# A change to a kernel

A Trainium2 kernel in raw Bass. Each change is traced through the code before it is run; then its result is given, and at the end why.

## The inputs

The reference program's inputs, by name, type and shape:

~~~text
x: float32 [16, 256, 512]
ctx_1024: float32 [16, 256, 512]
g_xattn: float32 [1]
g_ffn: float32 [1]
L0_xattn_Wq: float32 [512, 512]
L0_xattn_Wkv: float32 [512, 1024]
L0_ffn_gate_w: float32 [512, 8]
L0_ffn_gate_b: float32 [8]
L0_ffn_w1: float32 [8, 512, 512]
L0_ffn_b1: float32 [8, 512]
L0_ffn_w2: float32 [8, 512, 512]
L0_ffn_b2: float32 [8, 512]
L0_ffn_w3: float32 [8, 512, 512]
L0_ffn_b3: float32 [8, 512]
~~~

## The kernel

This version passes the check below. Parts that the changes do not touch are left out, as marked.

~~~python
from contextlib import ExitStack
import numpy as np
import concourse.bass as bass
from concourse import mybir
F32 = mybir.dt.float32
F32R = mybir.dt.float32r
I32 = mybir.dt.int32
U32 = mybir.dt.uint32
ALU = mybir.AluOpType
ACT = mybir.ActivationFunctionType
AX_X = mybir.AxisListType.X
P = 128
B, S, D, E = 16, 256, 512, 8
TOK = B * S
TOPK = 2
DC = D // P
RC = S // P
TILE = 256
TH = TILE // P
NT_MIN = TOK * TOPK // TILE
NT = NT_MIN + E - 1
REGION = TOK
NSLOT = E * REGION
EPS = 1e-5
SCALE = 1.0 / float(np.sqrt(D))
def need(eng, sem, value):
    if not isinstance(value, int) or value > 0:
        eng.wait_ge(sem, value)
def exists(m, count):
    return not isinstance(m, int) or 0 <= m < count
def pipeline(eng, body, first, loop_first, loop_end, end):
    for i in range(first, loop_first):
        body(i)
    with eng.Fori(loop_first, loop_end) as i:
        body(i)
    for i in range(loop_end, end):
        body(i)
BATCHES = (-2, 3, B - 3, B + 2)
AHEAD = 4
def tile_pipeline(eng, body, tiles):
    for j in range(-AHEAD, 2):
        body(j, AHEAD + 1)
    with eng.Fori(2, tiles - AHEAD) as j:
        body(j, AHEAD + 1)
    for left in range(AHEAD, 0, -1):
        body(tiles - left, left)
def has_tile(j, ahead, left):
    return ahead < left and (not isinstance(j, int) or j + ahead >= 0)
def flamingo_block(nc, x, ctx_t, g_xattn, g_ffn, wq_t, wk_t, wv, gate_w, gate_b,
                   w1, w2, w3, b1, b2, b3, out, xn2_dram, slot_tok, slot_w):
    x_v = x.rearrange("b (c p) d -> b p c d", p=P)
    out_v = out.rearrange("b (c p) d -> b p c d", p=P)
# ... lines 53 to 55 left out
    with ExitStack() as ctx:
        def sem(name):
            return ctx.enter_context(nc.semaphore(name))
        def alloc(stack, name, shape, dt):
            return stack.enter_context(nc.sbuf_tensor(name, shape, dt))
# ... lines 61 to 63 left out
        tg_attn = alloc(ctx, "tg_attn", [P, 1], F32)
        tg_ffn = alloc(ctx, "tg_ffn", [P, 1], F32)
        g_raw = alloc(ctx, "g_raw", [P, 2], F32)
        iota_i = alloc(ctx, "iota_i", [P, E], I32)
        ebase_i = alloc(ctx, "ebase_i", [P, E], I32)
        jidx_i = alloc(ctx, "jidx_i", [P, NT], I32)
        iota_e = alloc(ctx, "iota_e", [P, E], F32)
# ... lines 71 to 79 left out
        with ExitStack() as tmp:
            alloc(tmp, "x_head_room", [P, 2 * RC * D], F32)
            wq_raw = alloc(tmp, "wq_raw", [P, DC, D], F32)
            wk_raw = alloc(tmp, "wk_raw", [P, DC, D], F32)
            wv_raw = alloc(tmp, "wv_raw", [P, DC, D], F32)
            wq_hi = alloc(tmp, "wq_hi", [P, DC, D], F32R)
            wq_lo = alloc(tmp, "wq_lo", [P, DC, D], F32R)
            wk_hi = alloc(tmp, "wk_hi", [P, DC, D], F32R)
            wk_lo = alloc(tmp, "wk_lo", [P, DC, D], F32R)
        x_all = alloc(ctx, "x_all", [P, B, RC, D], F32)
        with ExitStack() as ph:
# ... lines 91 to 94 left out
            c_raw = alloc(ph, "c_raw", [P, DC, S], F32)
            c_hi = alloc(ph, "c_hi", [P, DC, S], F32R)
            c_lo = alloc(ph, "c_lo", [P, DC, S], F32R)
            xn = alloc(ph, "xn", [P, RC, D], F32)
            xt_hi = alloc(ph, "xt_hi", [P, DC, S], F32R)
            xt_lo = alloc(ph, "xt_lo", [P, DC, S], F32R)
            qa_hi = alloc(ph, "qa_hi", [P, DC, S], F32R)
# ... lines 102 to 180 left out
        bank = [ctx.enter_context(nc.psum_tensor(f"bank{n}", [P, 512], F32)) for n in range(8)]
        bS = bank[0]
        bQ = [bank[1], bank[2]]
        bV = [bank[3], bank[4]]
        bG = [bank[5], bank[6]]
# ... lines 186 to 189 left out
        R_LOGIT = bR[0:E, 0:S]
        R_IND = bR[0:2 * E, 0:S]
        R_PROB = bR[:, 256:256 + RC * E]
        R_RANK = bR[:, 288:288 + RC * E]
        R_TOT = bR[:, 304:304 + RC * E]
# ... lines 195 to 201 left out
        s_wq_in = [sem(f"s_wq_in{n}") for n in range(DC)]
        s_wk_in = [sem(f"s_wk_in{n}") for n in range(DC)]
        s_wv_in = sem("s_wv_in")
        s_wq_hi, s_wk_hi, s_wv_hi, s_gw_hi = sem("s_wq_hi"), sem("s_wk_hi"), sem("s_wv_hi"), sem("s_gw_hi")
        s_wq_lo, s_wk_lo, s_wv_lo, s_gw_lo = sem("s_wq_lo"), sem("s_wk_lo"), sem("s_wv_lo"), sem("s_gw_lo")
        a_mm, a_his, a_los = sem("a_mm"), sem("a_his"), sem("a_los")
        x_in, c_in = sem("x_in"), sem("c_in")
        ln1_stat, ln1_small, xn_ready = sem("ln1_stat"), sem("ln1_small"), sem("xn_ready")
        ln2_stat, ln2_small, xn2_ready = sem("ln2_stat"), sem("ln2_small"), sem("xn2_ready")
        c_his, c_los = sem("c_his"), sem("c_los")
        tx_done, xt_his, xt_los = sem("tx_done"), sem("xt_his"), sem("xt_los")
        qa_done, qa_his, qa_los = sem("qa_done"), sem("qa_his"), sem("qa_los")
        sc_done, nbias_ready, exp_done = sem("sc_done"), sem("nbias_ready"), sem("exp_done")
        tp_done, pt_his, pt_los = sem("tp_done"), sem("pt_his"), sem("pt_los")
        v_done, v_his, v_los = sem("v_done"), sem("v_his"), sem("v_los")
        pv_done, coef_ready, x2_done, xn2_out = sem("pv_done"), sem("coef_ready"), sem("x2_done"), sem("xn2_out")
        tg_done, gt_his, gt_los = sem("tg_done"), sem("gt_his"), sem("gt_los")
# ... lines 219 to 237 left out
        NTOP, NSTEP, NTAB = 9, 9, 15
        waited = {name: sem(f"waited_{name}") for name in ("sp", "act", "pool", "dve", "pe")}
        def wait_alone(eng, name):
            eng.sem_inc(waited[name], 1)
        def tiles_in_use(eng):
            eng.wait_ge(table_step, NTAB)
            return eng.value_load(extra[0:1, 0:1], min_val=0, max_val=NT - NT_MIN) + NT_MIN
        block = ctx.enter_context(nc.Block())
        @block.sync
        def _(sp):
# ... lines 248 to 250 left out
            sp.dma_start(x_all[:, 0], x_v[0]).then_inc(x_in, 16)
            sp.dma_start(g_raw[:, 0:1], g_xattn.rearrange("(a n) -> a n", a=1).broadcast_to([P, 1])).then_inc(s_small, 16)
            sp.dma_start(g_raw[:, 1:2], g_ffn.rearrange("(a n) -> a n", a=1).broadcast_to([P, 1])).then_inc(s_small, 16)
            sp.dma_start(gw_raw[:], gate_w).then_inc(s_small, 16)
            sp.dma_start(gb[:], gate_b.rearrange("(e n) -> e n", n=1)).then_inc(s_small, 16)
            sp.dma_start(wv_raw[:], wv).then_inc(s_wv_in, 16)
            sp.wait_ge(s_zero, 1)
            sp.dma_start(slot_tok.rearrange("(p n) a -> p (n a)", p=P), zeros[:].bitcast(U32)).then_inc(s_zero_dma, 16)
            sp.dma_start(slot_w.rearrange("(p n) a -> p (n a)", p=P), zeros[:]).then_inc(s_zero_dma, 16)
            def batch(b):
                if exists(b + 1, B):
                    need(sp, c_los, b + 1)
                    sp.dma_start(c_raw[:], ctx_t[b + 1] if isinstance(b, int) else
                                 ctx_t[bass.ds(b + 1, 1)].rearrange("a p c s -> (a p) c s")).then_inc(c_in, 16)
                if exists(b + 3, B):
                    need(sp, x_in, (b + 3) * 16)
                    if isinstance(b, int) and b + 3 == 2:
                        sp.wait_ge(a_mm, DC)
                        sp.wait_ge(s_wv_lo, 1)
                    sp.dma_start(x_all[:, bass.ds(b + 3, 1)], x_v[bass.ds(b + 3, 1)].rearrange("a p c d -> p a c d")
                                 ).then_inc(x_in, 16)
                if exists(b - 1, B):
                    need(sp, xn2_ready, RC * b)
                    sp.dma_start(xn2_v[bass.ds(b - 1, 1)].rearrange("a p c d -> p a c d"),
                                 xn2[:].rearrange("p (a c) d -> p a c d", a=1)).then_inc(xn2_out, 16)
            pipeline(sp, batch, *BATCHES)
            tiles = tiles_in_use(sp)
            def load_w(n, m):
                need(sp, w_los[n], m)
                wait_alone(sp, "sp")
                e = sp.value_load(table[0:1, bass.ds(m, 1), 0:1], min_val=0, max_val=E - 1)
                sp.dma_start(w_raw[n][:], w_dram[n][bass.ds(e, 1)].rearrange("a p c d -> (a p) c d")
                             ).then_inc(w_in[n], 16)
            def load_b(n, m):
                wait_alone(sp, "sp")
                e = sp.value_load(table[0:1, bass.ds(m, 1), 0:1], min_val=0, max_val=E - 1)
                sp.dma_start(bias[n][:], b_dram[n][bass.ds(e, 1)].rearrange("a p c -> (a p) c")
                             ).then_inc(b_in[n], 16)
# ... lines 289 to 294 left out
            def tile(j, left):
                if has_tile(j, 1, left):
                    if not isinstance(j, int) or j + 1 > 0:
                        load_w(2, j + 1)
                    need(sp, relu_done[1], DC * (j + 1))
                    load_b(1, j + 1)
                if has_tile(j, 2, left):
                    if not isinstance(j, int) or j + 2 > 0:
                        load_w(1, j + 2)
                    need(sp, relu_done[0], DC * (j + 2))
                    load_b(0, j + 2)
                if has_tile(j, 3, left):
                    if not isinstance(j, int) or j + 3 > 0:
                        load_w(0, j + 3)
                if has_tile(j, 1, left):
                    need(sp, part_done, j + 1)
                    load_b(2, j + 1)
                    wait_alone(sp, "sp")
                    r = sp.value_load(table[0:1, bass.ds(j + 1, 1), 1:2], min_val=0, max_val=NSLOT - TILE)
                    sp.dma_start(wb[:], slot_w[bass.ds(r, TILE)].rearrange("n a -> a n").broadcast_to([P, TILE])
                                 ).then_inc(wb_in, 16)
                if has_tile(j, 4, left) and (not isinstance(j, int) or j + 4 > 0):
                    load_idx(j + 4)
# ... lines 318 to 331 left out
        def _(pool):
# ... lines 333 to 345 left out
            pool.iota(jidx_i[:], pattern=[[1, NT]], base=0, channel_multiplier=0).then_inc(s_iota, 1)
            pool.iota(tokall[:], pattern=[[P, B * RC]], base=0, channel_multiplier=1).then_inc(s_iota, 1)
            pool.wait_ge(s_pool_const, 5)
            def small_ln(mv, rn, done, m):
                wait_alone(pool, "pool")
                pool.tensor_scalar(rn[:, 0, :], mv[:, :, 1], EPS, None, ALU.add).then_inc(done, 1)
                pool.tensor_scalar(rn[:, 2, :], mv[:, :, 0], -1.0, None, ALU.mult).then_inc(done, 1)
                pool.wait_ge(done, 4 * m + 2)
                pool.tensor_tensor(rn[:, 1, :], rn[:, 0, :], mhalf[:], ALU.pow).then_inc(done, 1)
                pool.wait_ge(done, 4 * m + 3)
                pool.tensor_tensor(rn[:, 3, :], rn[:, 2, :], rn[:, 1, :], ALU.mult).then_inc(done, 1)
            def batch(b):
                if exists(b + 2, B):
                    need(pool, ln1_stat, RC * (b + 3))
                    need(pool, xn_ready, RC * (b + 2))
                    small_ln(mv1, rn1, ln1_small, b + 2)
                if exists(b - 2, B):
                    need(pool, slot_step, NSTEP * (b - 1))
                    if isinstance(b, int) and b == 2:
                        pool.wait_ge(s_zero_dma, 32)
                    wait_alone(pool, "pool")
                    for n in range(RC * TOPK):
                        pool.indirect_dma_start(slot_tok, bass.IndirectOffsetOnAxis(ap=slot_u[:, n:n + 1], axis=0),
                                                tok_u[:, n // TOPK:n // TOPK + 1], None).then_inc(tok_sent, 16)
                    for n in range(RC * TOPK):
                        pool.indirect_dma_start(slot_w, bass.IndirectOffsetOnAxis(ap=slot_u[:, n:n + 1], axis=0),
                                                w_out[:, n:n + 1], None).then_inc(w_sent, 16)
                if exists(b + 1, B):
                    need(pool, c_his, b + 2)
                    pool.tensor_tensor(c_lo[:], c_raw[:], c_hi[:].bitcast(F32), ALU.subtract).then_inc(c_los, 1)
                if exists(b, B):
                    need(pool, ln2_stat, RC * (b + 1))
                    need(pool, xn2_ready, RC * b)
                    small_ln(mv2, rn2, ln2_small, b)
            pipeline(pool, batch, *BATCHES)
            pool.wait_ge(xn2_out, 16 * B)
            def tile(j, left):
                if has_tile(j, 0, left):
                    for k in range(2):
                        pool.wait_ge(h_his[1], 2 * j + k + 1)
                        pool.tensor_tensor(h_lo[1][:, 2 * k:2 * k + 2], h[1][:, 2 * k:2 * k + 2],
                                           h_hi[1][:, 2 * k:2 * k + 2].bitcast(F32), ALU.subtract).then_inc(h_los[1], 1)
                if has_tile(j, 1, left):
                    for k in range(2):
                        pool.wait_ge(h_his[0], 2 * (j + 1) + k + 1)
                        pool.tensor_tensor(h_lo[0][:, 2 * k:2 * k + 2], h[0][:, 2 * k:2 * k + 2],
                                           h_hi[0][:, 2 * k:2 * k + 2].bitcast(F32), ALU.subtract).then_inc(h_los[0], 1)
                if has_tile(j, 3, left):
                    need(pool, idx_in, 16 * (j + 4))
                    need(pool, te_done, 2 * (j + 3))
                    wait_alone(pool, "pool")
                    for t in range(TH):
                        pool.indirect_dma_start(xg[:, t], None, xn2_dram,
                                                bass.IndirectOffsetOnAxis(ap=idx[:, t:t + 1], axis=0)
                                                ).then_inc(gathered, 16)
# ... lines 401 to 406 left out
        def _(act):
            def batch(b):
                if exists(b, B):
                    need(act, nbias_ready, 2 * (b + 1))
                    need(act, tp_done, b)
                    for c in range(RC):
                        act.activation(pexp[:, c], bS[:, c * S:(c + 1) * S], ACT.Exp, bias=nbias[:, c:c + 1],
                                       scale=SCALE, accum_out=ssum[:, c:c + 1]).then_inc(exp_done, 1)
                if exists(b + 1, B):
                    for k in range(2):
                        need(act, tx_done, 2 * (b + 1) + k + 1)
                        need(act, qa_done, 2 * (b + 1))
                        act.activation(xt_hi[:, 2 * k:2 * k + 2], bQ[k][:].rearrange("p (c s) -> p c s", c=2),
                                       ACT.Copy).then_inc(xt_his, 1)
                if exists(b + 2, B):
                    need(act, ln1_small, 4 * (b + 3))
                    need(act, tx_done, 2 * (b + 2))
                    for c in range(RC):
                        act.activation(xn[:, c], x_all[:, bass.ds(b + 2, 1), c].rearrange("p a d -> p (a d)"),
                                       ACT.Identity, bias=rn1[:, 3, c:c + 1], scale=rn1[:, 1, c:c + 1]
                                       ).then_inc(xn_ready, 1)
                if exists(b, B):
                    need(act, pv_done, 2 * b)
                    for k in range(RC):
                        need(act, v_done, 2 * b + k + 1)
                        act.activation(v_hi[:, k], bV[k][:], ACT.Copy).then_inc(v_his, 1)
                    need(act, tp_done, b + 1)
                    act.activation(pt_hi[:], bS[:].rearrange("p (c s) -> p c s", c=RC), ACT.Copy).then_inc(pt_his, 1)
                if exists(b - 1, B):
                    need(act, gate_done, b - 1)
                    for k in range(2):
                        need(act, tg_done, 2 * (b - 1) + k + 1)
                        act.activation(gt_hi[:, 2 * k:2 * k + 2], bG[k][:].rearrange("p (c s) -> p c s", c=2),
                                       ACT.Copy).then_inc(gt_his, 1)
                if exists(b + 1, B):
                    need(act, c_in, 16 * (b + 2))
                    need(act, v_done, 2 * (b + 1))
                    act.activation(c_hi[:], c_raw[:], ACT.Copy).then_inc(c_his, 1)
                    need(act, sc_done, b + 1)
                    for k in range(2):
                        need(act, qa_done, 2 * (b + 1) + k + 1)
                        act.activation(qa_hi[:, 2 * k:2 * k + 2], bQ[k][:].rearrange("p (c s) -> p c s", c=2),
                                       ACT.Copy).then_inc(qa_his, 1)
                if exists(b - 1, B):
                    need(act, gmax_ready, 2 * b)
                    act.activation(gexp[:], logit[:], ACT.Exp, bias=gmax[:, 1:2], accum_out=gsum[:, 0:1]
                                   ).then_inc(gexp_done, 1)
                if exists(b, B):
                    need(act, ln2_small, 4 * (b + 1))
                    need(act, tg_done, 2 * b)
                    need(act, xn2_out, 16 * b)
                    for c in range(RC):
                        act.activation(xn2[:, c], x_all[:, bass.ds(b, 1), c].rearrange("p a d -> p (a d)"),
                                       ACT.Identity, bias=rn2[:, 3, c:c + 1], scale=rn2[:, 1, c:c + 1]
                                       ).then_inc(xn2_ready, 1)
            for n in range(DC):
                act.wait_ge(s_wq_in[n], 16)
                act.activation(wq_hi[:, n], wq_raw[:, n], ACT.Copy).then_inc(s_wq_hi, 1)
            batch(-2)
            act.wait_ge(s_wv_in, 16)
            act.activation(wv_hi[:], wv_raw[:], ACT.Copy).then_inc(s_wv_hi, 1)
            for n in range(DC):
                act.wait_ge(a_mm, n + 1)
                act.activation(a_hi[:, n], bA[n][:], ACT.Copy).then_inc(a_his, 1)
            act.wait_ge(s_small, 64)
            act.activation(tg_attn[:], g_raw[:, 0:1], ACT.Tanh).then_inc(s_tanh, 1)
            act.activation(tg_ffn[:], g_raw[:, 1:2], ACT.Tanh).then_inc(s_tanh, 1)
            act.activation(gw_hi[:], gw_raw[:], ACT.Copy).then_inc(s_gw_hi, 1)
            pipeline(act, batch, -1, *BATCHES[1:])
            def split_w(n, m):
                act.wait_ge(w_in[n], 16 * (m + 1))
                need(act, l_done[n], 2 * m)
                act.activation(w_hi[n][:], w_raw[n][:], ACT.Copy).then_inc(w_his[n], 1)
            def relu(n, m):
                act.wait_ge(b_in[n], 16 * (m + 1))
# ... lines 482 to 487 left out
            def tile(j, left):
                if has_tile(j, 0, left):
                    split_w(2, j)
                    relu(1, j)
                if has_tile(j, 1, left):
                    split_w(1, j + 1)
                    relu(0, j + 1)
                if has_tile(j, 2, left):
                    split_w(0, j + 2)
                    need(act, l_done[0], 2 * (j + 2))
                    for k in range(2):
                        act.wait_ge(te_done, 2 * (j + 2) + k + 1)
                        act.activation(et_hi[:, 2 * k:2 * k + 2], bT[k][:].rearrange("p (c s) -> p c s", c=2),
                                       ACT.Copy).then_inc(et_his, 1)
# ... lines 502 to 507 left out
        def _(dve):
# ... lines 509 to 514 left out
            def stats(src_batch, st, mv, done, step_sem_base):
                wait_alone(dve, "dve")
                for c in range(RC):
                    dve.bn_stats(st[:, c], x_all[:, bass.ds(src_batch, 1), c].rearrange("p a d -> p (a d)")
                                 ).then_inc(bn_step, 1)
                dve.wait_ge(bn_step, step_sem_base + RC)
                wait_alone(dve, "dve")
                for c in range(RC):
                    dve.bn_aggr(mv[:, c], st[:, c]).then_inc(done, 1)
            def low(dst, src, hi, done):
                dve.tensor_tensor(dst, src, hi.bitcast(F32), ALU.subtract).then_inc(done, 1)
            def two(bk):
                return bk[:].rearrange("p (c s) -> p c s", c=2)
            def batch(b):
                if exists(b, B):
                    need(dve, sc_done, b + 1)
                    dve.tensor_reduce(smax[:], bS[:].rearrange("p (c s) -> p c s", c=RC), AX_X, ALU.max
                                      ).then_inc(nbias_ready, 1)
                    dve.wait_ge(nbias_ready, 2 * b + 1)
                    dve.tensor_scalar(nbias[:], smax[:], -SCALE, None, ALU.mult).then_inc(nbias_ready, 1)
                if exists(b + 2, B):
                    need(dve, x_in, 16 * (b + 3))
                    need(dve, ln1_small, 4 * (b + 2))
                    stats(b + 2, st1, mv1, ln1_stat, bn_before(b + 2, True))
                if exists(b + 1, B):
                    for k in range(2):
                        need(dve, xt_his, 2 * (b + 1) + k + 1)
                        low(xt_lo[:, 2 * k:2 * k + 2], two(bQ[k]), xt_hi[:, 2 * k:2 * k + 2], xt_los)
                if exists(b - 2, B):
                    m = b - 2
                    need(dve, rank_done, m + 1)
                    dve.tensor_copy(ind16[:, bass.ds(m * S, S)], R_IND).then_inc(slot_step, 1)
                    dve.tensor_tensor(base[:, 1], base[:, 0], R_TOT[:, 0:E], ALU.add).then_inc(slot_step, 1)
                    dve.wait_ge(slot_step, NSTEP * m + 2)
                    dve.tensor_tensor(full[:].rearrange("p c e -> p (c e)"), R_RANK,
# ... lines 550 to 559 left out
                    dve.tensor_copy(slot_u[:], pos[:].rearrange("p c k -> p (c k)")).then_inc(slot_step, 1)
                    dve.tensor_copy(tok_u[:], tokall[:, bass.ds(m * RC, RC)]).then_inc(slot_step, 1)
                    dve.tensor_copy(w_out[:].rearrange("p (c k) -> p c k", c=RC), top[:, :, 0:TOPK]
                                    ).then_inc(slot_step, 1)
                if exists(b, B):
                    for k in range(RC):
                        need(dve, v_his, 2 * b + k + 1)
                        low(v_lo[:, k], bV[k][:], v_hi[:, k], v_los)
                    need(dve, pt_his, b + 1)
                    low(pt_lo[:], two(bS), pt_hi[:], pt_los)
                if exists(b - 1, B):
                    for k in range(2):
                        need(dve, gt_his, 2 * (b - 1) + k + 1)
                        low(gt_lo[:, 2 * k:2 * k + 2], two(bG[k]), gt_hi[:, 2 * k:2 * k + 2], gt_los)
                if exists(b + 1, B):
                    for k in range(2):
                        need(dve, qa_his, 2 * (b + 1) + k + 1)
# ... lines 577 to 603 left out
                if exists(b - 1, B):
# ... lines 605 to 623 left out
                    for r in range(2):
                        dve.tensor_tensor(ind2[:, :, r], oh[:, :, 0], oh[:, :, 1], ALU.add).then_inc(top_step, 1)
            def bn_before(m, first_norm):
                if first_norm:
                    seconds = m - 2 if not isinstance(m, int) else max(0, m - 2)
                    return RC * (m + seconds)
                firsts = m + 3 if not isinstance(m, int) else min(B, m + 3)
                return RC * (m + firsts)
            for n in range(DC):
                dve.wait_ge(s_wk_in[n], 16)
                dve.tensor_copy(wk_hi[:, n], wk_raw[:, n]).then_inc(s_wk_hi, 1)
                dve.wait_ge(s_wq_hi, n + 1)
                low(wq_lo[:, n], wq_raw[:, n], wq_hi[:, n], s_wq_lo)
                dve.wait_ge(s_wk_hi, n + 1)
                low(wk_lo[:, n], wk_raw[:, n], wk_hi[:, n], s_wk_lo)
            batch(-2)
            dve.wait_ge(s_wv_hi, 1)
            low(wv_lo[:], wv_raw[:], wv_hi[:], s_wv_lo)
            for n in range(DC):
                dve.wait_ge(a_his, n + 1)
                low(a_lo[:, n], bA[n][:], a_hi[:, n], a_los)
            dve.wait_ge(s_gw_hi, 1)
            low(gw_lo[:], gw_raw[:], gw_hi[:], s_gw_lo)
            dve.wait_ge(s_tanh, 2)
            pipeline(dve, batch, -1, *BATCHES[1:])
            step = [0]
            def link(ins):
                step[0] += 1
                ins.then_inc(table_step, 1)
                dve.wait_ge(table_step, step[0])
# ... lines 654 to 675 left out
            def split_w(n, m):
                dve.wait_ge(w_his[n], m + 1)
                low(w_lo[n][:], w_raw[n][:], w_hi[n][:], w_los[n])
            def h_high(n, m):
                need(dve, l_done[n + 1], 2 * m)
                for k in range(2):
                    dve.wait_ge(relu_done[n], DC * m + 2 * k + 2)
                    dve.tensor_copy(h_hi[n][:, 2 * k:2 * k + 2], h[n][:, 2 * k:2 * k + 2]).then_inc(h_his[n], 1)
            def tile(j, left):
                if has_tile(j, 0, left):
                    split_w(2, j)
                    h_high(1, j)
                if has_tile(j, 1, left):
                    split_w(1, j + 1)
                    h_high(0, j + 1)
                if has_tile(j, 2, left):
                    split_w(0, j + 2)
                    for k in range(2):
                        dve.wait_ge(et_his, 2 * (j + 2) + k + 1)
                        low(et_lo[:, 2 * k:2 * k + 2], two(bT[k]), et_hi[:, 2 * k:2 * k + 2], et_los)
                if has_tile(j, 0, left):
                    dve.wait_ge(b_in[2], 16 * (j + 1))
                    dve.wait_ge(wb_in, 16 * (j + 1))
                    dve.tensor_scalar(nb3[:], bias[2][:], -1.0, None, ALU.mult).then_inc(wsum_step, 1)
                    dve.tensor_reduce(wsum[:], wb[:], AX_X, ALU.add).then_inc(wsum_step, 1)
                    dve.wait_ge(wsum_step, 2 * j + 2)
                    for oc in range(DC):
                        if oc % 2 == 0:
                            dve.wait_ge(l_done[2], 2 * j + oc // 2 + 1)
                        z = bL[2][oc // 2][:, (oc % 2) * TILE:(oc % 2 + 1) * TILE]
                        dve.scalar_tensor_tensor(out=junk[:].rearrange("p (h t) -> p h t", h=TH),
                                                 in0=z.rearrange("p (h t) -> p h t", h=TH), scalar=nb3[:, oc:oc + 1],
                                                 in1=wb[:].rearrange("p (t h) -> p h t", h=TH),
                                                 op0=ALU.max, op1=ALU.mult,
                                                 accum_out=acc[:, oc:oc + 1]).then_inc(tail_small, 1)
                        dve.wait_ge(tail_small, DC * j + oc + 1)
                    dve.scalar_tensor_tensor(out=vparts[:, bass.ds(j, 1)].rearrange("p a c -> p (a c)"),
                                             in0=bias[2][:], scalar=wsum[:, 0:1], in1=acc[:],
                                             op0=ALU.mult, op1=ALU.add).then_inc(part_done, 1)
# ... lines 715 to 717 left out
            def vlink(ins):
                vstep[0] += 1
                ins.then_inc(v_step, 1)
                dve.wait_ge(v_step, vstep[0])
# ... lines 722 to 741 left out
        def _(pe):
            def split_product(out_ap, left, right, done=None):
                n = len(left[0])
                for i in range(n):
                    lh, ll, rh, rl = left[0][i], left[1][i], right[0][i], right[1][i]
                    pe.matmul(out_ap, lh, rh, start=(i == 0), stop=False)
                    pe.matmul(out_ap, lh, rl, start=False, stop=False)
                    last = pe.matmul(out_ap, ll, rh, start=False, stop=(i == n - 1))
                if done is not None:
                    last.then_inc(done, 1)
            def cols(hi, lo, a, width):
                return ([hi[:, c, a:a + width] for c in range(hi.shape[1])],
                        [lo[:, c, a:a + width] for c in range(lo.shape[1])])
            def transpose_rows(src, banks, done):
                for dc in range(DC):
                    for c in range(RC):
                        last = pe.transpose(banks[dc // 2][:, (dc % 2) * S + c * P:(dc % 2) * S + (c + 1) * P],
                                            src[:, c, dc * P:(dc + 1) * P], ident[:])
                    if dc % 2 == 1:
                        last.then_inc(done, 1)
# ... lines 762 to 775 left out
            def batch(b):
                if exists(b, B):
                    need(pe, qa_los, 2 * (b + 1))
                    need(pe, c_los, b + 1)
                    need(pe, pt_los, b)
                    for c in range(RC):
                        split_product(bS[:, c * S:(c + 1) * S], cols(qa_hi, qa_lo, c * P, P), cols(c_hi, c_lo, 0, S),
                                      sc_done if c == RC - 1 else None)
                if exists(b + 1, B):
                    need(pe, xn_ready, RC * (b + 2))
                    need(pe, qa_los, 2 * (b + 1))
                    transpose_rows(xn, bQ, tx_done)
                if exists(b - 2, B):
                    need(pe, top_step, NTOP * (b - 1))
                    ind = ind2[:, :, 0]
                    pe.matmul(R_RANK, tri[:], ind, start=True, stop=True)
                    pe.matmul(R_TOT, ones[:], ind, start=True, stop=True)
                    for c in range(RC):
                        last = pe.transpose(bR[0:2 * E, c * P:(c + 1) * P],
                                            ind2[:, c].rearrange("p r e -> p (r e)"), ident[:])
                    last.then_inc(rank_done, 1)
                if exists(b, B):
                    need(pe, x2_done, 2 * b)
                    for c in range(RC):
                        split_product(bV[c][:], cols(c_hi, c_lo, c * P, P), cols(wv_hi, wv_lo, 0, D), v_done)
                    need(pe, exp_done, RC * (b + 1))
                    for k in range(RC):
                        for c in range(RC):
                            last = pe.transpose(bS[:, k * S + c * P:k * S + (c + 1) * P],
                                                pexp[:, c, k * P:(k + 1) * P], ident[:])
                    last.then_inc(tp_done, 1)
                if exists(b - 1, B):
                    need(pe, xn2_ready, RC * b)
                    need(pe, gt_los, 2 * (b - 1))
                    transpose_rows(xn2, bG, tg_done)
                if exists(b + 1, B):
                    need(pe, xt_los, 2 * (b + 2))
                    for n in range(DC):
                        split_product(bQ[n // 2][:, (n % 2) * S:(n % 2 + 1) * S], cols(a_hi, a_lo, n * P, P),
                                      cols(xt_hi, xt_lo, 0, S), qa_done if n % 2 == 1 else None)
                if exists(b - 1, B):
                    need(pe, gt_los, 2 * b)
                    need(pe, slot_step, NSTEP * (b - 2) + 4)
                    split_product(R_LOGIT, cols(gw_hi, gw_lo, 0, E), cols(gt_hi, gt_lo, 0, S), gate_done)
                if exists(b, B):
                    need(pe, pt_los, b + 1)
                    need(pe, v_los, 2 * (b + 1))
                    for c in range(RC):
                        split_product(bV[c][:], cols(pt_hi, pt_lo, c * P, P), cols(v_hi, v_lo, 0, D), pv_done)
                if exists(b - 1, B):
                    need(pe, probs_ready, b)
                    wait_alone(pe, "pe")
                    for c in range(RC):
                        last = pe.transpose(R_PROB[:, c * E:(c + 1) * E], probs[:, c * P:(c + 1) * P],
                                            ident[0:E, 0:E])
                    last.then_inc(pt8_done, 1)
            pipeline(pe, batch, *BATCHES)
            def layer(n, m, src_hi, src_lo):
                for oc in range(DC):
                    split_product(bL[n][oc // 2][:, (oc % 2) * TILE:(oc % 2 + 1) * TILE],
                                  cols(w_hi[n], w_lo[n], oc * P, P), cols(src_hi, src_lo, 0, TILE),
                                  l_done[n] if oc % 2 == 1 else None)
            def tile(j, left):
                if has_tile(j, 0, left):
                    need(pe, w_los[1], j + 1)
                    need(pe, h_los[0], 2 * (j + 1))
                    need(pe, relu_done[1], DC * j)
                    layer(1, j, h_hi[0], h_lo[0])
                if has_tile(j, 1, left):
                    need(pe, w_los[0], j + 2)
                    need(pe, et_los, 2 * (j + 2))
                    need(pe, relu_done[0], DC * (j + 1))
                    layer(0, j + 1, et_hi, et_lo)
                if has_tile(j, 2, left):
                    need(pe, gathered, 16 * TH * (j + 3))
                    need(pe, et_los, 2 * (j + 2))
                    transpose_rows(xg, bT, te_done)
                if has_tile(j, 0, left):
                    need(pe, w_los[2], j + 1)
                    need(pe, h_los[1], 2 * (j + 1))
                    need(pe, part_done, j)
                    layer(2, j, h_hi[1], h_lo[1])
# ... lines 858 to 871 left out
def _chunks(a):
    lead = a.shape[:-2]
    a = a.reshape(*lead, a.shape[-2] // P, P, a.shape[-1])
    return np.ascontiguousarray(np.swapaxes(a, -3, -2))
def kernel(x, ctx_1024, g_xattn, g_ffn, L0_xattn_Wq, L0_xattn_Wkv, L0_ffn_gate_w, L0_ffn_gate_b,
# ... lines 877 to 879 left out
    wkv = np.asarray(L0_xattn_Wkv)
    arrays = {
        "x": np.ascontiguousarray(x),
        "ctx_t": _chunks(np.swapaxes(np.asarray(ctx_1024), 1, 2)),
        "g_xattn": np.ascontiguousarray(g_xattn),
        "g_ffn": np.ascontiguousarray(g_ffn),
        "wq_t": _chunks(np.asarray(L0_xattn_Wq).T),
# ... lines 887 to 898 left out
    args = [nc.dram_tensor(f"in_{k}", a.shape, F32, kind="ExternalInput").ap() for k, a in arrays.items()]
    out = nc.dram_tensor("out", (B, S, D), F32, kind="ExternalOutput").ap()
    xn2_dram = nc.dram_tensor("xn2_dram", (TOK, D), F32).ap()
    slot_tok = nc.dram_tensor("slot_tok", (NSLOT, 1), U32).ap()
    slot_w = nc.dram_tensor("slot_w", (NSLOT, 1), F32).ap()
# ... lines 904 to 907 left out
~~~

## The check

Each version is built for the chip and then run in the instruction-level simulator with its race detector on. The run must end, and the outputs must be finite and agree with the reference within bounds. A version can fail by a data race, a semaphore race, a deadlock, NaN or inf, wrong values, a read of memory that it has not written, or a refusal by the build. The simulator fills memory that was never written with NaN and refuses most reads of bytes that still belong to an earlier tile.

## Change 1, to the kernel above

~~~diff
--- before.py
+++ after.py
@@ -35,7 +35,7 @@
         body(i)
     for i in range(loop_end, end):
         body(i)
-BATCHES = (-2, 3, B - 3, B + 2)
+BATCHES = (-1, 3, B - 3, B + 2)
 AHEAD = 4
 def tile_pipeline(eng, body, tiles):
     for j in range(-AHEAD, 2):
@@ -46,7 +46,7 @@
         body(tiles - left, left)
 def has_tile(j, ahead, left):
     return ahead < left and (not isinstance(j, int) or j + ahead >= 0)
-def flamingo_block(nc, x, ctx_t, g_xattn, g_ffn, wq_t, wk_t, wv, gate_w, gate_b,
+def flamingo_block(nc, x, x_t, ctx_t, g_xattn, g_ffn, wq_t, wk_t, wv, gate_w, gate_b,
                    w1, w2, w3, b1, b2, b3, out, xn2_dram, slot_tok, slot_w):
     x_v = x.rearrange("b (c p) d -> b p c d", p=P)
     out_v = out.rearrange("b (c p) d -> b p c d", p=P)
@@ -64,6 +64,7 @@
         tg_attn = alloc(ctx, "tg_attn", [P, 1], F32)
         tg_ffn = alloc(ctx, "tg_ffn", [P, 1], F32)
         g_raw = alloc(ctx, "g_raw", [P, 2], F32)
+        wq_mean = alloc(ctx, "wq_mean", [P, DC, 2], F32)
         iota_i = alloc(ctx, "iota_i", [P, E], I32)
         ebase_i = alloc(ctx, "ebase_i", [P, E], I32)
         jidx_i = alloc(ctx, "jidx_i", [P, NT], I32)
@@ -95,7 +96,7 @@
             c_raw = alloc(ph, "c_raw", [P, DC, S], F32)
             c_hi = alloc(ph, "c_hi", [P, DC, S], F32R)
             c_lo = alloc(ph, "c_lo", [P, DC, S], F32R)
-            xn = alloc(ph, "xn", [P, RC, D], F32)
+            xt_raw = alloc(ph, "xt_raw", [P, DC, S], F32)
             xt_hi = alloc(ph, "xt_hi", [P, DC, S], F32R)
             xt_lo = alloc(ph, "xt_lo", [P, DC, S], F32R)
             qa_hi = alloc(ph, "qa_hi", [P, DC, S], F32R)
@@ -206,10 +207,11 @@
         s_wq_lo, s_wk_lo, s_wv_lo, s_gw_lo = sem("s_wq_lo"), sem("s_wk_lo"), sem("s_wv_lo"), sem("s_gw_lo")
         a_mm, a_his, a_los = sem("a_mm"), sem("a_his"), sem("a_los")
         x_in, c_in = sem("x_in"), sem("c_in")
-        ln1_stat, ln1_small, xn_ready = sem("ln1_stat"), sem("ln1_small"), sem("xn_ready")
+        ln1_stat, ln1_small, xt_in = sem("ln1_stat"), sem("ln1_small"), sem("xt_in")
+        s_wq_sum, s_wq_mean, s_wq_c = sem("s_wq_sum"), sem("s_wq_mean"), sem("s_wq_c")
         ln2_stat, ln2_small, xn2_ready = sem("ln2_stat"), sem("ln2_small"), sem("xn2_ready")
         c_his, c_los = sem("c_his"), sem("c_los")
-        tx_done, xt_his, xt_los = sem("tx_done"), sem("xt_his"), sem("xt_los")
+        xt_his, xt_los = sem("xt_his"), sem("xt_los")
         qa_done, qa_his, qa_los = sem("qa_done"), sem("qa_his"), sem("qa_los")
         sc_done, nbias_ready, exp_done = sem("sc_done"), sem("nbias_ready"), sem("exp_done")
         tp_done, pt_his, pt_los = sem("tp_done"), sem("pt_his"), sem("pt_los")
@@ -257,6 +259,7 @@
             sp.wait_ge(s_zero, 1)
             sp.dma_start(slot_tok.rearrange("(p n) a -> p (n a)", p=P), zeros[:].bitcast(U32)).then_inc(s_zero_dma, 16)
             sp.dma_start(slot_w.rearrange("(p n) a -> p (n a)", p=P), zeros[:]).then_inc(s_zero_dma, 16)
+            sp.dma_start(xt_raw[:], x_t[0]).then_inc(xt_in, 16)
             def batch(b):
                 if exists(b + 1, B):
                     need(sp, c_los, b + 1)
@@ -273,6 +276,11 @@
                     need(sp, xn2_ready, RC * b)
                     sp.dma_start(xn2_v[bass.ds(b - 1, 1)].rearrange("a p c d -> p a c d"),
                                  xn2[:].rearrange("p (a c) d -> p a c d", a=1)).then_inc(xn2_out, 16)
+                if exists(b + 2, B) and not (isinstance(b, int) and b + 2 == 0):
+                    need(sp, xt_los, b + 2)
+                    sp.dma_start(xt_raw[:], x_t[b + 2] if isinstance(b, int) else
+                                 x_t[bass.ds(b + 2, 1)].rearrange("a p c s -> (a p) c s")).then_inc(xt_in, 16)
+            batch(-2)
             pipeline(sp, batch, *BATCHES)
             tiles = tiles_in_use(sp)
             def load_w(n, m):
@@ -346,19 +354,23 @@
             pool.iota(jidx_i[:], pattern=[[1, NT]], base=0, channel_multiplier=0).then_inc(s_iota, 1)
             pool.iota(tokall[:], pattern=[[P, B * RC]], base=0, channel_multiplier=1).then_inc(s_iota, 1)
             pool.wait_ge(s_pool_const, 5)
-            def small_ln(mv, rn, done, m):
+            def inverse_deviation(mv, rn, done, m):
                 wait_alone(pool, "pool")
                 pool.tensor_scalar(rn[:, 0, :], mv[:, :, 1], EPS, None, ALU.add).then_inc(done, 1)
-                pool.tensor_scalar(rn[:, 2, :], mv[:, :, 0], -1.0, None, ALU.mult).then_inc(done, 1)
+                pool.wait_ge(done, 4 * m + 1)
+                pool.tensor_tensor(rn[:, 1, :], rn[:, 0, :], mhalf[:], ALU.pow).then_inc(done, 1)
                 pool.wait_ge(done, 4 * m + 2)
-                pool.tensor_tensor(rn[:, 1, :], rn[:, 0, :], mhalf[:], ALU.pow).then_inc(done, 1)
-                pool.wait_ge(done, 4 * m + 3)
-                pool.tensor_tensor(rn[:, 3, :], rn[:, 2, :], rn[:, 1, :], ALU.mult).then_inc(done, 1)
+                wait_alone(pool, "pool")
             def batch(b):
-                if exists(b + 2, B):
-                    need(pool, ln1_stat, RC * (b + 3))
-                    need(pool, xn_ready, RC * (b + 2))
-                    small_ln(mv1, rn1, ln1_small, b + 2)
+                if exists(b + 1, B):
+                    need(pool, ln1_stat, RC * (b + 2))
+                    need(pool, exp_done, RC * (b + 1))
+                    inverse_deviation(mv1, rn1, ln1_small, b + 1)
+                    pool.tensor_scalar(rn1[:, 2, :], rn1[:, 1, :], SCALE, None, ALU.mult).then_inc(ln1_small, 1)
+                    pool.tensor_scalar(rn1[:, 3, :], rn1[:, 1, :], -SCALE, None, ALU.mult).then_inc(ln1_small, 1)
+                if exists(b + 1, B):
+                    need(pool, c_his, b + 2)
+                    pool.tensor_tensor(c_lo[:], c_raw[:], c_hi[:].bitcast(F32), ALU.subtract).then_inc(c_los, 1)
                 if exists(b - 2, B):
                     need(pool, slot_step, NSTEP * (b - 1))
                     if isinstance(b, int) and b == 2:
@@ -370,13 +382,13 @@
                     for n in range(RC * TOPK):
                         pool.indirect_dma_start(slot_w, bass.IndirectOffsetOnAxis(ap=slot_u[:, n:n + 1], axis=0),
                                                 w_out[:, n:n + 1], None).then_inc(w_sent, 16)
-                if exists(b + 1, B):
-                    need(pool, c_his, b + 2)
-                    pool.tensor_tensor(c_lo[:], c_raw[:], c_hi[:].bitcast(F32), ALU.subtract).then_inc(c_los, 1)
                 if exists(b, B):
                     need(pool, ln2_stat, RC * (b + 1))
                     need(pool, xn2_ready, RC * b)
-                    small_ln(mv2, rn2, ln2_small, b)
+                    inverse_deviation(mv2, rn2, ln2_small, b)
+                    pool.tensor_scalar(rn2[:, 2, :], mv2[:, :, 0], -1.0, None, ALU.mult).then_inc(ln2_small, 1)
+                    pool.wait_ge(ln2_small, 4 * b + 3)
+                    pool.tensor_tensor(rn2[:, 3, :], rn2[:, 2, :], rn2[:, 1, :], ALU.mult).then_inc(ln2_small, 1)
             pipeline(pool, batch, *BATCHES)
             pool.wait_ge(xn2_out, 16 * B)
             def tile(j, left):
@@ -411,25 +423,21 @@
                     need(act, tp_done, b)
                     for c in range(RC):
                         act.activation(pexp[:, c], bS[:, c * S:(c + 1) * S], ACT.Exp, bias=nbias[:, c:c + 1],
-                                       scale=SCALE, accum_out=ssum[:, c:c + 1]).then_inc(exp_done, 1)
+                                       scale=rn1[:, 2, c:c + 1], accum_out=ssum[:, c:c + 1]).then_inc(exp_done, 1)
                 if exists(b + 1, B):
-                    for k in range(2):
-                        need(act, tx_done, 2 * (b + 1) + k + 1)
-                        need(act, qa_done, 2 * (b + 1))
-                        act.activation(xt_hi[:, 2 * k:2 * k + 2], bQ[k][:].rearrange("p (c s) -> p c s", c=2),
-                                       ACT.Copy).then_inc(xt_his, 1)
-                if exists(b + 2, B):
-                    need(act, ln1_small, 4 * (b + 3))
-                    need(act, tx_done, 2 * (b + 2))
-                    for c in range(RC):
-                        act.activation(xn[:, c], x_all[:, bass.ds(b + 2, 1), c].rearrange("p a d -> p (a d)"),
-                                       ACT.Identity, bias=rn1[:, 3, c:c + 1], scale=rn1[:, 1, c:c + 1]
-                                       ).then_inc(xn_ready, 1)
+                    act.wait_ge(xt_in, 16 * (b + 2))
+                    need(act, qa_done, 2 * (b + 1))
+                    act.activation(xt_hi[:], xt_raw[:], ACT.Copy).then_inc(xt_his, 1)
                 if exists(b, B):
                     need(act, pv_done, 2 * b)
                     for k in range(RC):
                         need(act, v_done, 2 * b + k + 1)
                         act.activation(v_hi[:, k], bV[k][:], ACT.Copy).then_inc(v_his, 1)
+                if exists(b + 1, B):
+                    need(act, c_in, 16 * (b + 2))
+                    need(act, v_done, 2 * (b + 1))
+                    act.activation(c_hi[:], c_raw[:], ACT.Copy).then_inc(c_his, 1)
+                if exists(b, B):
                     need(act, tp_done, b + 1)
                     act.activation(pt_hi[:], bS[:].rearrange("p (c s) -> p c s", c=RC), ACT.Copy).then_inc(pt_his, 1)
                 if exists(b - 1, B):
@@ -439,9 +447,6 @@
                         act.activation(gt_hi[:, 2 * k:2 * k + 2], bG[k][:].rearrange("p (c s) -> p c s", c=2),
                                        ACT.Copy).then_inc(gt_his, 1)
                 if exists(b + 1, B):
-                    need(act, c_in, 16 * (b + 2))
-                    need(act, v_done, 2 * (b + 1))
-                    act.activation(c_hi[:], c_raw[:], ACT.Copy).then_inc(c_his, 1)
                     need(act, sc_done, b + 1)
                     for k in range(2):
                         need(act, qa_done, 2 * (b + 1) + k + 1)
@@ -460,9 +465,10 @@
                                        ACT.Identity, bias=rn2[:, 3, c:c + 1], scale=rn2[:, 1, c:c + 1]
                                        ).then_inc(xn2_ready, 1)
             for n in range(DC):
-                act.wait_ge(s_wq_in[n], 16)
+                act.wait_ge(s_wq_mean, n + 1)
+                act.activation(wq_raw[:, n], wq_raw[:, n], ACT.Identity, bias=wq_mean[:, n, 1:2]).then_inc(s_wq_c, 1)
+                act.wait_ge(s_wq_c, n + 1)
                 act.activation(wq_hi[:, n], wq_raw[:, n], ACT.Copy).then_inc(s_wq_hi, 1)
-            batch(-2)
             act.wait_ge(s_wv_in, 16)
             act.activation(wv_hi[:], wv_raw[:], ACT.Copy).then_inc(s_wv_hi, 1)
             for n in range(DC):
@@ -472,7 +478,7 @@
             act.activation(tg_attn[:], g_raw[:, 0:1], ACT.Tanh).then_inc(s_tanh, 1)
             act.activation(tg_ffn[:], g_raw[:, 1:2], ACT.Tanh).then_inc(s_tanh, 1)
             act.activation(gw_hi[:], gw_raw[:], ACT.Copy).then_inc(s_gw_hi, 1)
-            pipeline(act, batch, -1, *BATCHES[1:])
+            pipeline(act, batch, *BATCHES)
             def split_w(n, m):
                 act.wait_ge(w_in[n], 16 * (m + 1))
                 need(act, l_done[n], 2 * m)
@@ -531,15 +537,24 @@
                     dve.tensor_reduce(smax[:], bS[:].rearrange("p (c s) -> p c s", c=RC), AX_X, ALU.max
                                       ).then_inc(nbias_ready, 1)
                     dve.wait_ge(nbias_ready, 2 * b + 1)
-                    dve.tensor_scalar(nbias[:], smax[:], -SCALE, None, ALU.mult).then_inc(nbias_ready, 1)
-                if exists(b + 2, B):
-                    need(dve, x_in, 16 * (b + 3))
-                    need(dve, ln1_small, 4 * (b + 2))
-                    stats(b + 2, st1, mv1, ln1_stat, bn_before(b + 2, True))
+                    need(dve, ln1_small, 4 * (b + 1))
+                    dve.tensor_tensor(nbias[:], smax[:], rn1[:, 3, :], ALU.mult).then_inc(nbias_ready, 1)
                 if exists(b + 1, B):
+                    need(dve, x_in, 16 * (b + 2))
+                    need(dve, ln1_small, 4 * (b + 1))
+                    stats(b + 1, st1, mv1, ln1_stat, bn_before(b + 1, True))
+                    need(dve, xt_his, b + 2)
+                    low(xt_lo[:], xt_raw[:], xt_hi[:], xt_los)
+                if exists(b, B):
+                    for k in range(RC):
+                        need(dve, v_his, 2 * b + k + 1)
+                        low(v_lo[:, k], bV[k][:], v_hi[:, k], v_los)
+                    need(dve, pt_his, b + 1)
+                    low(pt_lo[:], two(bS), pt_hi[:], pt_los)
+                if exists(b - 1, B):
                     for k in range(2):
-                        need(dve, xt_his, 2 * (b + 1) + k + 1)
-                        low(xt_lo[:, 2 * k:2 * k + 2], two(bQ[k]), xt_hi[:, 2 * k:2 * k + 2], xt_los)
+                        need(dve, gt_his, 2 * (b - 1) + k + 1)
+                        low(gt_lo[:, 2 * k:2 * k + 2], two(bG[k]), gt_hi[:, 2 * k:2 * k + 2], gt_los)
                 if exists(b - 2, B):
                     m = b - 2
                     need(dve, rank_done, m + 1)
@@ -561,16 +576,6 @@
                     dve.tensor_copy(tok_u[:], tokall[:, bass.ds(m * RC, RC)]).then_inc(slot_step, 1)
                     dve.tensor_copy(w_out[:].rearrange("p (c k) -> p c k", c=RC), top[:, :, 0:TOPK]
                                     ).then_inc(slot_step, 1)
-                if exists(b, B):
-                    for k in range(RC):
-                        need(dve, v_his, 2 * b + k + 1)
-                        low(v_lo[:, k], bV[k][:], v_hi[:, k], v_los)
-                    need(dve, pt_his, b + 1)
-                    low(pt_lo[:], two(bS), pt_hi[:], pt_los)
-                if exists(b - 1, B):
-                    for k in range(2):
-                        need(dve, gt_his, 2 * (b - 1) + k + 1)
-                        low(gt_lo[:, 2 * k:2 * k + 2], two(bG[k]), gt_hi[:, 2 * k:2 * k + 2], gt_los)
                 if exists(b + 1, B):
                     for k in range(2):
                         need(dve, qa_his, 2 * (b + 1) + k + 1)
@@ -625,18 +630,25 @@
                         dve.tensor_tensor(ind2[:, :, r], oh[:, :, 0], oh[:, :, 1], ALU.add).then_inc(top_step, 1)
             def bn_before(m, first_norm):
                 if first_norm:
-                    seconds = m - 2 if not isinstance(m, int) else max(0, m - 2)
+                    seconds = m - 1 if not isinstance(m, int) else max(0, m - 1)
                     return RC * (m + seconds)
-                firsts = m + 3 if not isinstance(m, int) else min(B, m + 3)
+                firsts = m + 2 if not isinstance(m, int) else min(B, m + 2)
                 return RC * (m + firsts)
+            def wq_minus_mean(n):
+                dve.wait_ge(s_wq_in[n], 16)
+                dve.tensor_reduce(wq_mean[:, n, 0:1], wq_raw[:, n], AX_X, ALU.add).then_inc(s_wq_sum, 1)
+                dve.wait_ge(s_wq_sum, n + 1)
+                dve.tensor_scalar(wq_mean[:, n, 1:2], wq_mean[:, n, 0:1], -1.0 / D, None, ALU.mult).then_inc(s_wq_mean, 1)
+            wq_minus_mean(0)
             for n in range(DC):
+                if n + 1 < DC:
+                    wq_minus_mean(n + 1)
                 dve.wait_ge(s_wk_in[n], 16)
                 dve.tensor_copy(wk_hi[:, n], wk_raw[:, n]).then_inc(s_wk_hi, 1)
                 dve.wait_ge(s_wq_hi, n + 1)
                 low(wq_lo[:, n], wq_raw[:, n], wq_hi[:, n], s_wq_lo)
                 dve.wait_ge(s_wk_hi, n + 1)
                 low(wk_lo[:, n], wk_raw[:, n], wk_hi[:, n], s_wk_lo)
-            batch(-2)
             dve.wait_ge(s_wv_hi, 1)
             low(wv_lo[:], wv_raw[:], wv_hi[:], s_wv_lo)
             for n in range(DC):
@@ -645,7 +657,7 @@
             dve.wait_ge(s_gw_hi, 1)
             low(gw_lo[:], gw_raw[:], gw_hi[:], s_gw_lo)
             dve.wait_ge(s_tanh, 2)
-            pipeline(dve, batch, -1, *BATCHES[1:])
+            pipeline(dve, batch, *BATCHES)
             step = [0]
             def link(ins):
                 step[0] += 1
@@ -781,10 +793,10 @@
                     for c in range(RC):
                         split_product(bS[:, c * S:(c + 1) * S], cols(qa_hi, qa_lo, c * P, P), cols(c_hi, c_lo, 0, S),
                                       sc_done if c == RC - 1 else None)
-                if exists(b + 1, B):
-                    need(pe, xn_ready, RC * (b + 2))
-                    need(pe, qa_los, 2 * (b + 1))
-                    transpose_rows(xn, bQ, tx_done)
+                if exists(b, B):
+                    need(pe, x2_done, 2 * b)
+                    for c in range(RC):
+                        split_product(bV[c][:], cols(c_hi, c_lo, c * P, P), cols(wv_hi, wv_lo, 0, D), v_done)
                 if exists(b - 2, B):
                     need(pe, top_step, NTOP * (b - 1))
                     ind = ind2[:, :, 0]
@@ -795,9 +807,6 @@
                                             ind2[:, c].rearrange("p r e -> p (r e)"), ident[:])
                     last.then_inc(rank_done, 1)
                 if exists(b, B):
-                    need(pe, x2_done, 2 * b)
-                    for c in range(RC):
-                        split_product(bV[c][:], cols(c_hi, c_lo, c * P, P), cols(wv_hi, wv_lo, 0, D), v_done)
                     need(pe, exp_done, RC * (b + 1))
                     for k in range(RC):
                         for c in range(RC):
@@ -809,7 +818,8 @@
                     need(pe, gt_los, 2 * (b - 1))
                     transpose_rows(xn2, bG, tg_done)
                 if exists(b + 1, B):
-                    need(pe, xt_los, 2 * (b + 2))
+                    need(pe, xt_los, b + 2)
+                    need(pe, qa_los, 2 * (b + 1))
                     for n in range(DC):
                         split_product(bQ[n // 2][:, (n % 2) * S:(n % 2 + 1) * S], cols(a_hi, a_lo, n * P, P),
                                       cols(xt_hi, xt_lo, 0, S), qa_done if n % 2 == 1 else None)
@@ -880,6 +890,7 @@
     wkv = np.asarray(L0_xattn_Wkv)
     arrays = {
         "x": np.ascontiguousarray(x),
+        "x_t": _chunks(np.swapaxes(np.asarray(x), 1, 2)),
         "ctx_t": _chunks(np.swapaxes(np.asarray(ctx_1024), 1, 2)),
         "g_xattn": np.ascontiguousarray(g_xattn),
         "g_ffn": np.ascontiguousarray(g_ffn),
~~~

### Trace

**Step 1. The diff in order.**
- `BATCHES` starts at -1. SP gains an explicit `batch(-2)`; the ACT and DVE ones go.
- New operand `x_t`; new `wq_mean` [P,4,2]; `xn` [P,2,512] becomes `xt_raw` [P,4,256].
- Semaphores: `xn_ready` and `tx_done` leave; `xt_in`, `s_wq_sum`, `s_wq_mean`, `s_wq_c` come.
- SP: loads of `xt_raw`.
- Pool: `small_ln` becomes `inverse_deviation`; norm 1 moves to b+1, guarded by `exp_done`; `c_lo` precedes the scatter.
- ACT: Exp scale from `rn1[:, 2]`; `xt_hi` from `xt_raw` in one piece; `xn` writes go; `c_hi` moves before `pt_hi`; `wq_raw` is centred in place.
- DVE: nbias uses `rn1[:, 3]`; stats at b+1; one `xt_lo`; v/pt/gt lows precede the slot work; `bn_before` changes; `wq_minus_mean` added.
- PE: `xn` transposes go; V product moves up; qa waits `xt_los, b + 2` and `qa_los, 2 * (b + 1)`.
- Host: `x_t`.

**Step 2. Arithmetic.** Does centring Wq replace centring x? `wq_raw[p, n, :]` is output column n*128+p over all 512 inputs, so the free-axis sum times `-1.0 / D` is minus the mean over inputs. Then x·(W − mean) = (x − mean x)·W. The remaining rstd is per query, which is the partition of `bS` for chunk c. Exp gets scale SCALE*rstd and bias −SCALE*rstd*max; rstd is positive, so the row maximum stays the maximum. `x_t` is [B,P,DC,S], the layout matmul needs. The values agree, up to small rounding.

**Step 3. Sizes.** `xn` has 1024 floats per partition and `xt_raw` also 4*256 = 1024. `wq_mean` adds 32 bytes. The full total cannot be formed. `tmp` is 8 KiB head room + 7*8 KiB = 64 KiB, exactly `x_all` (16*2*512*4), so `xt_raw`, allocated after `x_all`, does not lie on the weights. Its early load is safe there.

**Step 4. Preamble.** Can ACT overwrite `wq_raw[:, n]` while DVE still sums it? `s_wq_mean` n+1 follows the tensor_scalar, which follows `dve.wait_ge(s_wq_sum, n + 1)`. ACT's Copy waits `s_wq_c`, n+1; DVE's low waits `s_wq_hi`, n+1. For n=0 the order is sum, mean, centre, hi, lo. DVE does mean(1) before low(0), on other bytes. For n=3 no further mean is asked. The mean chain's own waits are on the input DMA and itself; on DVE's queue mean(2) and mean(3) also stand behind low(0) and low(1), whose ACT work needs only means issued before them, so no cycle forms. `x_all[2]` lands on `wq_raw`, and its load retains `a_mm, DC` and `s_wv_lo, 1`. PE's prologue lines are left out; its unchanged waits on the splits are not judged.

**Step 5. `xt_raw`, trips by hand.** Load 0 is in the SP prologue. SP `batch(-2)` loads x[1] and skips xt by `b + 2 == 0`. At b=-1 ACT waits 16, writes `xt_hi`; DVE waits `xt_his` 1, increments `xt_los` to 1; SP waits 1 and loads xt[1]. At b=5: load 7 waits `xt_los` 7, made by DVE's index 6 at b=5. At b=13 load 15 waits 15; at b=14 ACT waits 16*16, total loads 16. Only one xt load is in flight, so its sixteenfold count cannot mix two loads.

May ACT overwrite `xt_hi` under a reader? DVE's last read precedes `xt_los` b+1, which precedes the load ACT waits for. PE's last read is covered by `qa_done, 2 * (b + 1)`. `xt_lo` inherits this through `xt_his`.

**Step 6. Removed transposes.** Their waits were `xn_ready` and `qa_los`. The latter now stands before the qa product, which protects `bQ` from qa_hi/qa_lo of batch b. PE writes bank k=1 while ACT reads bank k=0, after `qa_done`; different banks.

**Step 7. Pool norms.** Counts for m: add 4m+1, pow 4m+2, then two multiplies to 4m+4. Both multiplies read `rn1[:, 1]` after the wait for 4m+2. For norm 2 the mean multiply gives 4b+3, waited, then 4b+4. The cross-core warning for consecutive Pool instructions in the Trainium skill's GPSIMD Engine Reference is met: each dependent read has a completion wait.

Is `rn1` overwritten under Exp? m=b+1 waits `exp_done, RC * (b + 1)`, which covers Exp of b; nbias of b precedes that Exp. RAW: DVE waits `ln1_small` 4(b+1), and ACT's wait on `nbias_ready` 2(b+1) carries it to `rn1[:, 2]`. `mv1` is rewritten after `ln1_small, 4 * (b + 1)`.

**Step 8. bn counts.** Before stats m=b+1, there are m firsts and m−1 seconds. m=0: 0; m=1: 2; m=5: 2*(5+4)=18. For the second norm m, firsts are m+2, capped at 16: m=15 gives 2*(15+16)=62. This suits a second norm placed after the first in the trip; that call is in left-out lines.

**Step 9. `c_hi` moved.** It waits `c_in` 16(b+2) and `v_done` 2(b+1). The Trainium skill's TensorE page says matmuls complete in program order, and scores precede V, so V completion covers the score readers. The old Pool read of `c_hi` is covered because SP issued the new `c_raw` after `c_los` b+1. New `c_lo` waits `c_his`, after the same V completion.

**Step 10. V moved up.** It waits `x2_done` 2b, made from pv of b−1. `c_los` b+1 was already awaited before scores. `v_hi` waits `pv_done` 2b; old `v_lo` in trip b−1 preceded that pv. pexp transposes keep `exp_done`.

**Step 11. A cycle?** In trip b: scores need qa and c from trip b−1; nbias needs norm 1 from b−1; Exp follows; stats(b+1) need x and that same norm 1 from b−1. Pool norm(b+1) needs those stats and Exp(b), neither behind this Pool work. V(b), v_hi, c_hi, Pool c_lo run on. Rank(b−2) needs top_step of trip b−1. pexp transpose, pt_hi, pt_lo follow. xn2 transpose, gt_hi, gt_lo, then slot work, which needs the earlier rank. Logit needs both `gt_los` 2b and slot step 4, now issued in that DVE order. Scatter follows the slots, then Pool norm 2. At b=-1 no Exp is awaited; at b=15 no b+1 work exists; at b=16 only old tails run. Loop b=3..12 reaches x index 15 and xt 14, in range.

**Step 12. Operands and phase end.** ACT reads [P,1] fp32 scale and bias; Pool touches SBUF only; the F32R split matches that of `c_raw`. Weight loads through `tiles_in_use` follow DVE's table, hence the last xt_lo; left-out early loads cannot be judged.

**Step 13. Weighing.** No fault emerged in the printed lines. The riskiest new access is Exp's read of `rn1[:, 2]`, closed by `need(dve, ln1_small, 4 * (b + 1))` forward and `need(pool, exp_done, RC * (b + 1))` backward. A pass is forecast, with remaining risk in omitted lines.

Verdict before the run: it passes the check (chance of passing: 85 in 100).

### Result

The version passed the check.

## Why change 1 passed

A near version read memory that it had not written, or went out of bounds:

~~~text
RuntimeError: Attempt to read data for sbuf tensor wk_hi (id: 33) accessed memory that's potentially conflicting with
  - a_hi (line 60, 
~~~

From that version to this one:

~~~diff
--- before.py
+++ after.py
@@ -65,4 +65,5 @@
         tg_ffn = alloc(ctx, "tg_ffn", [P, 1], F32)
         g_raw = alloc(ctx, "g_raw", [P, 2], F32)
+        wq_mean = alloc(ctx, "wq_mean", [P, DC, 2], F32)
         iota_i = alloc(ctx, "iota_i", [P, E], I32)
         ebase_i = alloc(ctx, "ebase_i", [P, E], I32)
@@ -82,6 +83,4 @@
             wq_raw = alloc(tmp, "wq_raw", [P, DC, D], F32)
             wk_raw = alloc(tmp, "wk_raw", [P, DC, D], F32)
-            wq_mean = alloc(tmp, "wq_mean", [P, DC, 2], F32)
-            wq_c = alloc(tmp, "wq_c", [P, DC, D], F32)
             wv_raw = alloc(tmp, "wv_raw", [P, DC, D], F32)
             wq_hi = alloc(tmp, "wq_hi", [P, DC, D], F32R)
@@ -468,7 +467,7 @@
             for n in range(DC):
                 act.wait_ge(s_wq_mean, n + 1)
-                act.activation(wq_c[:, n], wq_raw[:, n], ACT.Identity, bias=wq_mean[:, n, 1:2]).then_inc(s_wq_c, 1)
+                act.activation(wq_raw[:, n], wq_raw[:, n], ACT.Identity, bias=wq_mean[:, n, 1:2]).then_inc(s_wq_c, 1)
                 act.wait_ge(s_wq_c, n + 1)
-                act.activation(wq_hi[:, n], wq_c[:, n], ACT.Copy).then_inc(s_wq_hi, 1)
+                act.activation(wq_hi[:, n], wq_raw[:, n], ACT.Copy).then_inc(s_wq_hi, 1)
             act.wait_ge(s_wv_in, 16)
             act.activation(wv_hi[:], wv_raw[:], ACT.Copy).then_inc(s_wv_hi, 1)
@@ -648,5 +647,5 @@
                 dve.tensor_copy(wk_hi[:, n], wk_raw[:, n]).then_inc(s_wk_hi, 1)
                 dve.wait_ge(s_wq_hi, n + 1)
-                low(wq_lo[:, n], wq_c[:, n], wq_hi[:, n], s_wq_lo)
+                low(wq_lo[:, n], wq_raw[:, n], wq_hi[:, n], s_wq_lo)
                 dve.wait_ge(s_wk_hi, n + 1)
                 low(wk_lo[:, n], wk_raw[:, n], wk_hi[:, n], s_wk_lo)
~~~

The tightest place is the centring of Wq. The temporaries share their bytes with `x_all`, and everything allocated after it starts at or after the end of `x_all`. `x_head_room` (8 KiB) and seven weight buffers of 8 KiB make 64 KiB, exactly the 16*2*512*4 bytes of `x_all`. In this version `wk_hi` spans 48 to 56 KiB and `wk_lo` 56 to 64 KiB, so neither reaches a later buffer.

The near version put `wq_mean` (32 bytes) and `wq_c` (8 KiB) in `tmp`, making 72 KiB + 32 bytes. By the same order `wk_hi` then ended at 64 KiB + 32 bytes. The message names `wk_hi` and `a_hi`. The alloc line of `a_hi` is left out, so its start at the end of `x_all` is likely. `a_hi` is written after `act.wait_ge(a_mm, n + 1)`, while later products may still need `wk_hi`.

Two lines prevent this: `wq_mean = alloc(ctx, ...)`, and the in-place activation on `wq_raw[:, n]`, which needs no `wq_c`. The second is safe because `act.wait_ge(s_wq_mean, n + 1)` follows DVE's sum, and both readers follow `s_wq_c`. The deciding rule, that a buffer must not outlive its bytes, comes from the code's allocation order and the message.

On a chip. No chip run of this version is shown, and a pass in the simulator leaves that open.

The trace in hindsight. The forecast was right. Step 3 decided the space question: it counted 64 KiB of temporaries against the 64 KiB of `x_all`. Step 4 closed the in-place write by the chain from `s_wq_mean` to `s_wq_c` to `s_wq_hi`. Step 13 chose Exp's read of `rn1[:, 2]` as the riskiest access, while the near run failed over the weight buffers; the trace never asked what one more temporary would overlap. Steps 4, 8 and 12 rested partly on left-out lines: PE's prologue, the second stats call and the early weight loads. The pass settles those for the simulator.

To carry over. When a prologue gains a scratch buffer in a stack whose bytes later buffers reuse, add up the stack against the buffer laid over it, since even 32 bytes can push a live operand into the next one. If the work is done in place instead, check that the earlier reader has finished before the overwrite.
